# A change to a kernel

A Trainium2 kernel in Tile. Each change is traced through the code before it is run; then its result is given, and at the end why.

## The inputs

From the reference program:

~~~python
kernel_name = 'mk_seq_postln_d1_jaxref_r8_310f0e'
~~~

The reference program's inputs, by name, type and shape:

~~~text
L0_attn_x: float32 [16, 512, 128]
L0_attn_Wq: float32 [128, 128]
L0_attn_Wk: float32 [128, 128]
L0_attn_Wv: float32 [128, 128]
L0_attn_Wo: float32 [128, 128]
L0_attn_G1: float32 [128, 8]
L0_attn_G2: float32 [8, 128]
L0_attn_gamma: float32 [128]
L0_attn_beta: float32 [128]
L0_attn_theta: float32 [16, 1, 8]
L0_ffn_router_w: float32 [8, 128]
L0_ffn_rg: float32 [8, 128, 512]
L0_ffn_ru: float32 [8, 128, 512]
L0_ffn_rd: float32 [8, 512, 128]
L0_ffn_sg: float32 [128, 1024]
L0_ffn_su: float32 [128, 1024]
L0_ffn_sd: float32 [1024, 128]
~~~

## The kernel

This version passes the check below. Parts that the changes do not touch are left out, as marked.

~~~python
import math
from contextlib import ExitStack
import concourse.bass as bass
import concourse.tile as tile
from concourse import mybir
from concourse.bass import ds, ts
from concourse.masks import make_identity
from concourse._compat import with_exitstack
F32 = mybir.dt.float32
I32 = mybir.dt.int32
AF = mybir.ActivationFunctionType
ALU = mybir.AluOpType
AX = mybir.AxisListType
PSUM = bass.MemoryType.PSUM
DRAM = bass.MemoryType.DRAM
ORDERED = {mybir.EngineType.PE, mybir.EngineType.Activation, mybir.EngineType.DVE, mybir.EngineType.Pool}
P = 128
B, N, D = 16, 512, 128
NC = N // P
T = B * N
NT = T // P
E, CAP, IR, IS = 8, 1280, 512, 1024
NS = CAP // P
NSLOT = E * CAP
# ... lines 25 to 29 left out
C1 = 102944.0 / 2 ** 14
C2 = 2.0 * math.pi - C1
MAGIC = 1.5 * 2.0 ** 23
PI_BELOW = 3.141592
HALF = P // 2
# ... lines 35 to 55 left out
):
    nc = tc.nc
    outv = out.rearrange("(t p) d -> p t d", p=P)
    keep = ctx.enter_context(tc.tile_pool(name="keep", bufs=1))
    dram = ctx.enter_context(tc.tile_pool(name="dram", bufs=1, space=DRAM))
    small = ctx.enter_context(tc.tile_pool(name="small", bufs=4))
    hp = ctx.enter_context(tc.tile_pool(name="hid", bufs=3))
# ... lines 63 to 65 left out
    ident = keep.tile([P, P], F32, name="ident")
# ... lines 67 to 73 left out
    base = x1T.rearrange("p (t d) -> p t d", d=D)
# ... lines 75 to 77 left out
    count = keep.tile([P, E], F32, name="count")
# ... lines 79 to 82 left out
    def ln_stats(src, mv, n):
        st = small.tile([P, n, 6], F32, tag="st", name="st")
# ... lines 85 to 96 left out
        nc.scalar.activation(root, var, AF.Sqrt, bias=eps_col)
# ... lines 98 to 100 left out
    def shared_steps(b):
# ... lines 102 to 104 left out
        half = IS // P // 2
        def gate_half(i):
            if i % half == 0:
                h[i // half] = hp.tile([P, half, N], F32, tag="h", name=f"h_{b}_{i}")
# ... lines 109 to 118 left out
        def up_half(i):
            pool, tag = home["u"]
            pu = pool.tile([P, N], F32, tag=tag, name=f"pu_{b}_{i}")
            nc.tensor.matmul(pu, su_sb[:, ts(i, P)], seq, start=True, stop=True)
            nc.vector.tensor_tensor(h[i // half][:, i % half, :], h.pop(("s", i)), pu, ALU.mult)
            latest[0] = h[i // half][:, i % half, 0:1]
        def down_half(c, k):
            if k == 0:
                pool, tag = home["d"]
                h["d"] = pool.tile([P, D], F32, tag=tag, name=f"pd_{b}_{c}")
            pd = h["d"]
            for i in range(k * half, k * half + half):
                nc.tensor.matmul(
                    pd, h[k][:, i - k * half, ts(c, P)], sd_sb[:, i, :], start=(i == 0), stop=(i == IS // P - 1)
                )
            if k == 1:
                t = b * NC + c
                nc.vector.tensor_tensor(base[:, t, :], pd, x1[:, t, 0:D], ALU.add)
                done.add(t)
# ... lines 138 to 147 left out
    latest = [None]
    UP_NS, DOWN_NS = 860, 890
    def shared_order(seqs):
        steps, behind = [], []
        for b in seqs:
            up, down = shared_steps(b)
            steps += up[:4] + behind + up[4:]
            behind = down
        return steps + behind
    feed = shared_order(range(B))
    groups = [(0, 6), (6, 12), (12, 16)]
    with ExitStack() as ph:
        cst = ph.enter_context(tc.tile_pool(name="cst", bufs=1))
        wk1 = ph.enter_context(tc.tile_pool(name="wk1", bufs=1))
# ... lines 162 to 171 stand in the diff
            xts[b] = xT = wk2.tile([P, NC, P + HALF], F32, tag="xT", name=f"xT_{b}")
            nc.sync.dma_start(xT, xt[b])
        def load_x(b):
            xs[b] = x_sb = xp.tile([P, NC, D], F32, tag="x_sb", name=f"x_{b}")
            nc.sync.dma_start(x_sb, x[b].rearrange("(c p) d -> p c d", p=P))
        ordered = ExitStack()
        ordered.enter_context(tc.manual_schedule(engines=ORDERED))
        if True:
            th_row = cst.tile([1, D + HALF], F32, name="th_row")
            nc.scalar.dma_start(th_row, theta.unsqueeze(0))
            W = cst.tile([P, 512], F32, name="W")
            nc.scalar.dma_start(W, wqkv)
            g1t_sb = cst.tile([8, D], F32, name="g1t_sb")
            nc.sync.dma_start(g1t_sb, g1t)
            g2_sb = cst.tile([8, D], F32, name="g2_sb")
            nc.sync.dma_start(g2_sb, g2)
            xts[0] = wk2.tile([P, NC, P + HALF], F32, tag="xT", name="xT_0")
            nc.sync.dma_start(xts[0][:, 0:1], xt[0, :, 0:1])
            nc.sync.dma_start(xts[0][:, 1:], xt[0, :, 1:])
            ones = cst.tile([P, P], F32, name="ones")
            nc.vector.memset(ones, 1.0)
            zcol = cst.tile([P, 1], F32, name="zcol")
            nc.vector.memset(zcol, 0.0)
            half_pi = cst.tile([P, 1], F32, name="half_pi")
            nc.vector.memset(half_pi, math.pi / 2)
            by_turn = cst.tile([1, P], F32, name="by_turn")
            nc.vector.memset(by_turn, 1.0 / (2.0 * math.pi))
            warm = cst.tile([P, 1], F32, name="warm")
            nc.scalar.activation(warm, half_pi, AF.Silu)
            load_x(0)
            wo_sb = cst.tile([P, D], F32, name="wo_sb")
            rw_sb = cst.tile([P, 32], F32, name="rw_sb")
            nc.vector.memset(rw_sb, 0.0)
            gam = cst.tile([P, D], F32, name="gam")
            bet = cst.tile([P, D], F32, name="bet")
            load_xT(1)
            nc.sync.dma_start(wo_sb, wo)
            nc.sync.dma_start(rw_sb[:, 0:E], router_t)
            nc.sync.dma_start(gam, gamma.partition_broadcast(P))
            nc.sync.dma_start(bet, beta.partition_broadcast(P))
            load_x(1)
            posi = cst.tile([P, NC], I32, name="posi")
            nc.gpsimd.iota(posi, pattern=[[P, NC]], base=0, channel_multiplier=1)
            pos = cst.tile([P, 2, NC], F32, name="pos")
            nc.vector.tensor_copy(pos[:, 0, :], posi)
            posj = cst.tile([P, NC], I32, name="posj")
            for at, of in ((0, HALF), (HALF, 0)):
                nc.gpsimd.iota(posj[at : at + HALF, :], pattern=[[P, NC]], base=of, channel_multiplier=1)
# ... lines 220 to 229 stand in the diff
            pth = ps_w.tile([P, M], F32, tag="w", name="pth")
            nc.tensor.matmul(pth, ones[0:1, :], th_row, start=True, stop=True)
            ptu = ps_w.tile([P, M], F32, tag="w", name="ptu")
            nc.tensor.matmul(ptu, by_turn, th_row, start=True, stop=True)
            pg = ps_w.tile([P, D], F32, tag="w", name="pg12")
            nc.tensor.matmul(pg, g1t_sb, g2_sb, start=True, stop=True)
            cst_tok = cst.tile([P, NC, 2, 16, 2, 8], F32, name="cst_tok")
            scratch = hp.tile([P, 10, M], F32, tag="h", name="scratch")
            turns_of = wk1.tile([P, M], F32, tag="o", name="turns_of")
            th_sb = wk1.tile([P, M], F32, tag="w", name="th_sb")
            both = (slice(0, D), 0), (slice(D, M), 1)
            def linear(c, th):
                for m, order in both:
# ... lines 243 to 285 stand in the diff
            bmask = cst.tile([P, 64], F32, name="bmask")
            nc.gpsimd.memset(bmask, 1.0)
            same_head = bmask.rearrange("p (a i u d) -> p a i u d", i=2, u=2, d=8)
            nc.gpsimd.affine_select(
                same_head, same_head, pattern=[[-64, 2], [-16, 2], [-32, 2], [0, 8]], compare_op=ALU.is_ge, fill=0.0,
                base=0, channel_multiplier=1,
            )
            nc.gpsimd.affine_select(
                same_head, same_head, pattern=[[64, 2], [16, 2], [32, 2], [0, 8]], compare_op=ALU.is_ge, fill=0.0,
                base=15, channel_multiplier=-1,
            )
            for at in (0, HALF):
                rows = causal[at : at + HALF, :]
# ... lines 299 to 305 stand in the diff
            startrow = cst.tile([P, E], F32, name="startrow")
            goes_on = {}
            for n in sorted({(b1 - b0) * NC for b0, b1 in groups}):
                goes_on[n] = cst.tile([P, E, n + 1], F32, name=f"goes_on{n}")
            tri = cst.tile([P, P], F32, name="tri")
            toki = cst.tile([P, NT], I32, name="toki")
# ... lines 312 to 321 stand in the diff
            nc.gpsimd.affine_select(
# ... lines 323 to 475 stand in the diff
            po = ps_w.tile([P, NC, D], F32, tag="w", name=f"po_{b}")
            for c in range(NC):
                nc.tensor.matmul(po[:, c, :], oT[:, ts(c, P)], wo_sb, start=True, stop=True)
            nc.gpsimd.tensor_tensor(x_sb, x_sb, bet.unsqueeze(1).to_broadcast([P, NC, D]), ALU.add)
            yield
            o = wk1.tile([P, NC, D], F32, tag="o", name=f"o_{b}")
            nc.vector.scalar_tensor_tensor(o, gate, 1.0, po, ALU.add, ALU.mult)
            yield
            mv = small.tile([P, NC, 2], F32, tag="mv", name="mv")
            ln_stats(o, mv, NC)
            r = rstd_of(mv[:, :, 1], NC, LN_EPS)
            yield
            w = wk1.tile([P, NC, D], F32, tag="w", name=f"w_{b}")
            nb1 = small.tile([P, NC], F32, tag="nb1", name="nb1")
            nc.vector.scalar_tensor_tensor(nb1, mv[:, :, 0], -1.0, r, ALU.mult, ALU.mult)
            for c in range(NC):
                nc.scalar.activation(
                    w[:, c, :], o[:, c, :], AF.Identity, bias=nb1[:, c : c + 1], scale=r[:, c : c + 1]
# ... lines 494 to 497 left out
            nc.vector.tensor_tensor(w, w, gam.unsqueeze(1).to_broadcast([P, NC, D]), ALU.mult)
            nc.vector.tensor_tensor(w, w, x_sb, ALU.add)
# ... lines 500 to 506 left out
            nc.vector.scalar_tensor_tensor(nb, mv2[:, :, 0], -1.0, r2, ALU.mult, ALU.mult)
            def normed_rows(*chunks):
                for c in chunks:
                    nc.scalar.activation(
                        x1[:, b * NC + c, 0:D], w[:, c, :], AF.Identity, bias=nb[:, c : c + 1], scale=r2[:, c : c + 1]
                    )
            normed_rows(0, 1)
            sq = small.tile([P, NC], F32, tag="sq", name="sq")
            nc.vector.tensor_tensor(sq, r2, r2, ALU.mult)
            nc.vector.tensor_tensor(sq, sq, mv2[:, :, 1], ALU.mult)
            nc.vector.tensor_scalar(sq, sq, RMS_EPS, None, ALU.add)
            nc.gpsimd.tensor_tensor(rms[:, mine], sq, neghalf[:, :NC], ALU.pow)
            yield
            normed_rows(2, 3)
            yield
            px1 = ps_w.tile([P, N], F32, tag="w", name=f"px1_{b}")
# ... lines 523 to 528 stand in the diff
                nc.tensor.matmul(
                    plg[32 * c : 32 * c + 32, :], rw_sb, x1T[:, ds(b * N + c * P, P)], start=True, stop=True
                )
            lg = wk1.tile([P, P], F32, tag="lg", name=f"lg_{b}")
            nc.scalar.copy(lg, plg)
            yield
            yield
            plt = ps_w.tile([P, NC, 32], F32, tag="w", name=f"plt_{b}")
            nc.tensor.transpose(plt.rearrange("p c e -> p (c e)"), lg, ident)
            nc.vector.tensor_copy(logits[:, mine, :], plt[:, :, 0:E])
            normed.add(b)
        def route(b0, b1):
            t0, n = b0 * NC, (b1 - b0) * NC
            mine = slice(t0, t0 + n)
            def wide(name):
                return rp.tile([P, n, E], F32, tag=name, name=f"{name}_{b0}")
            def narrow(name):
                return rp.tile([P, n], F32, tag=name, name=f"{name}_{b0}")
            def by_token(t):
                return t.unsqueeze(2).to_broadcast([P, n, E])
            def by_expert(t):
                return t.unsqueeze(1).to_broadcast([P, n, E])
            prob = wide("prob")
            nc.vector.tensor_tensor(prob, logits[:, mine, :], by_token(rms[:, mine]), ALU.mult)
            yield
            top = narrow("top")
# ... lines 555 to 557 left out
            yield "exp"
            nc.scalar.activation(prob, prob, AF.Exp)
            yield "wait"
            tot = narrow("tot")
            nc.vector.tensor_reduce(tot, prob, AX.X, ALU.add)
# ... lines 563 to 565 left out
            nc.vector.tensor_tensor(prob, prob, by_token(tot), ALU.mult)
            yield
            nc.vector.scalar_tensor_tensor(prob, prob, FLT_MIN, prob, ALU.is_ge, ALU.mult)
            yield
            tops = rp.tile([P, 2, n], F32, tag="tops", name=f"tops_{b0}")
            hots = rp.tile([P, 2, n, E], F32, tag="hots", name=f"hots_{b0}")
# ... lines 572 to 590 left out
            both = narrow("both")
# ... lines 592 to 599 left out
            yield "wait"
# ... lines 601 to 604 left out
            tots = rp.tile([P, E, n + 1], F32, tag="tots", name=f"tots_{b0}")
            nc.scalar.copy(tots[:, :, 1:], pin[:, 1].rearrange("p t e -> p e t"))
            inside = rp.tile([P, n, E], F32, tag="sel", name=f"inside_{b0}")
            nc.scalar.copy(inside, pin[:, 0])
            nc.vector.tensor_copy(tots[:, :, 0], count)
            yield
            sums = rp.tile([P, E, n + 1], F32, tag="sums", name=f"sums_{b0}")
            nc.vector.tensor_tensor_scan(
                sums.rearrange("p e t -> p (e t)"), goes_on[n].rearrange("p e t -> p (e t)"),
                tots.rearrange("p e t -> p (e t)"), 0.0, ALU.mult, ALU.add,
            )
            yield
            rank = rp.tile([P, n, E], F32, tag="prob", name=f"rank_{b0}")
            nc.vector.tensor_tensor(rank, sums[:, :, :n].rearrange("p e t -> p t e"), inside, ALU.add)
            nc.vector.tensor_copy(count, sums[:, :, n])
            yield
            nc.vector.tensor_tensor(tmp, rank, by_expert(startrow), ALU.add)
            yield
            nc.vector.scalar_tensor_tensor(tmp, rank, float(CAP), tmp, ALU.is_lt, ALU.mult)
            yield
            nc.vector.tensor_tensor(hots, hots, tmp.unsqueeze(1).to_broadcast([P, 2, n, E]), ALU.mult)
            yield
            slot = rp.tile([P, 2, n], F32, tag="slot", name=f"slot_{b0}")
            nc.vector.tensor_reduce(slot, hots, AX.X, ALU.add)
            yield
            nc.vector.tensor_scalar(idx[:, :, mine], slot, float(NSLOT), None, ALU.add)
            scatters.extend((k, t) for t in range(t0, t0 + n) for k in range(2))
        def scatter(k, t):
            i = nc.gpsimd.indirect_dma_start(
                out=xg_dram[:, :],
                out_offset=bass.IndirectOffsetOnAxis(ap=idx[:, k, t : t + 1], axis=0),
                in_=x1[:, t, :],
                in_offset=None,
                bounds_check=NSLOT - 1,
                oob_is_err=False,
            )
            tc.declare_no_dep(i.ins, group="scatter", reason="rows of different slots")
            tc.add_to_no_dep_group("scatter", i.ins)
        beat = cst.tile([P, 1], F32, name="beat")
        def scatter_behind(column=None):
            if scatters:
                if column is not None:
# ... lines 647 to 652 stand in the diff
        def advance(gens, slot=None):
            for g in list(gens):
                if told.get(id(g)) == slot:
                    told[id(g)] = next(g, gens)
# ... lines 657 to 671 stand in the diff
                g = todo[0][1]
                if told.get(id(g)) not in (None, slot):
                    return
                r = told[id(g)] = next(g, todo)
                if r is todo:
                    todo.pop(0)
                    del told[id(g)]
                if r is not None:
                    return
        def stopped(*what):
            if todo and told.get(id(todo[0][1])) in what:
                told[id(todo[0][1])] = None
# ... lines 684 to 779 stand in the diff
                    fill(fills.pop(0))
                t += 1
        ordered.close()
    with ExitStack() as ph:
        wp = ph.enter_context(tc.tile_pool(name="wexp", bufs=2))
        ep = ph.enter_context(tc.tile_pool(name="eio", bufs=2))
        esp = ph.enter_context(tc.tile_pool(name="esil", bufs=3))
        yp = ph.enter_context(tc.tile_pool(name="yrow", bufs=6))
        gp = ph.enter_context(tc.tile_pool(name="gath", bufs=3))
        fp = ph.enter_context(tc.tile_pool(name="fin", bufs=3))
        ps_g = ph.enter_context(tc.tile_pool(name="ps_g", bufs=3, space=PSUM))
        ps_d = ph.enter_context(tc.tile_pool(name="ps_d", bufs=2, space=PSUM))
# ... lines 792 to 794 left out
        def load_expert(e):
# ... lines 796 to 801 left out
            xg = wp.tile([P, NS, R], F32, tag="xg", name=f"xg_{e}")
            nc.sync.dma_start(xg, xg_dram[ts(e, CAP), :].rearrange("(c p) d -> p c d", p=P))
            got[e] = rg_sb, ru_sb, rd_sb, xg
        xgTs, targets, taken = {}, {}, {}
        def clear_rows(e, o0, n):
            if o0 == 0:
                taken[e] = ok = ep.tile([P, 2, NS], I32, tag="ok", name=f"ok_{e}")
                nc.vector.tensor_scalar(ok[:, 0], slotno, count[:, e : e + 1], -1.0, ALU.is_lt, ALU.mult)
                nc.vector.tensor_scalar(ok[:, 1], slotno, count[:, e : e + 1], float(NOBODY), ALU.is_ge, ALU.mult)
            here = slice(o0 // P, (o0 + n) // P)
            rows = got[e][3][:, here, :].bitcast(I32)
            nc.vector.tensor_tensor(
                rows, rows, taken[e][:, 0, here].unsqueeze(2).to_broadcast([P, n // P, R]), ALU.bitwise_and
            )
        def turn_rows(e, o0, n):
            if o0 == 0:
                xgTs[e] = ep.tile([P, CAP], F32, tag="xgT", name=f"xgT_{e}")
            xg = got[e][3]
            pt = ps_d.tile([P, N], F32, tag="d", name=f"ept_{e}_{o0}")
# ... lines 821 to 823 left out
        def targets_of(e):
            xg = got[e][3]
            mine = float(E - e)
            second = ep.tile([P, NS], F32, tag="second", name=f"second_{e}")
            nc.vector.tensor_scalar(second, xg[:, :, D + 1], mine, None, ALU.not_equal)
            to = ep.tile([P, NS], I32, tag="to", name=f"to_{e}")
# ... lines 830 to 836 left out
        def back(e, h, o0, c):
            to, wt = targets[e]
            at = o0 // P + c
# ... lines 840 to 861 left out
        def add_up(b):
            for k in range(2):
                t0 = b * NC
                m = sum(t in done for t in range(t0, t0 + NC))
                for to, c0, c1 in ((base[:, :, :], 0, m), (x1[:, :, 0:D], m, NC)):
                    if c0 < c1:
                        rows = to[:, t0 + c0 : t0 + c1, :]
# ... lines 869 to 875 left out
        def finish_lot(lot):
# ... lines 877 to 885 left out
            at = begun
# ... lines 887 to 890 left out
            at = begun
# ... lines 892 to 903 left out
        with tc.manual_schedule(engines=ORDERED):
# ... lines 905 to 919 left out
            for e in range(E):
                rg_sb, ru_sb, rd_sb, _ = got[e]
# ... lines 922 to 952 left out
            while feed or ends:
                if feed:
                    _, _, f = feed.pop(0)
# ... lines 956 to 976 left out
def kernel(**inputs):
# ... lines 978 to 987 left out
    first = _np.concatenate([a["Wq"].reshape(D, 16, 8), no_gate, kv[:, :, 0].reshape(D, 16, 8)], axis=2)
# ... lines 989 to 1017 left out
~~~

## The check

Each version is built for the chip and then run in the instruction-level simulator with its race detector on. The run must end, and the outputs must be finite and agree with the reference within bounds. A version can fail by a data race, a semaphore race, a deadlock, NaN or inf, wrong values, a read of memory that it has not written, or a refusal by the build. The simulator fills memory that was never written with NaN and refuses most reads of bytes that still belong to an earlier tile. Tile gives a tile its slot at its first write; tiles of one tag take their slots in the order in which the code first writes them, while other ready work may be reordered; a deadlock over slots is found when the kernel is built.

## Change 1, to the kernel above

~~~diff
--- before.py
+++ after.py
@@ -162,10 +162,10 @@
         wk2 = ph.enter_context(tc.tile_pool(name="wk2", bufs=2))
         wk3 = ph.enter_context(tc.tile_pool(name="wk3", bufs=3))
         xp = ph.enter_context(tc.tile_pool(name="xp", bufs=4))
-        etp = ph.enter_context(tc.tile_pool(name="etp", bufs=8))
+        etp = ph.enter_context(tc.tile_pool(name="etp", bufs=4))
         rp = ph.enter_context(tc.tile_pool(name="route", bufs=1))
-        ps_e = ph.enter_context(tc.tile_pool(name="ps_e", bufs=4, space=PSUM))
-        ps_w = ph.enter_context(tc.tile_pool(name="ps_w", bufs=4, space=PSUM))
+        ps_q = ph.enter_context(tc.tile_pool(name="ps_q", bufs=1, space=PSUM))
+        ps_w = ph.enter_context(tc.tile_pool(name="ps_w", bufs=6, space=PSUM))
         home.update(g=(ps_w, "w"), u=(ps_w, "w"), d=(ps_w, "w"))
         xs, xts = {}, {}
         def load_xT(b):
@@ -220,10 +220,8 @@
             nc.vector.tensor_copy(pos[:, 1, :], posj)
             rowi = cst.tile([P, 1], I32, name="rowi")
             nc.gpsimd.iota(rowi, pattern=[[0, 1]], base=0, channel_multiplier=1)
-            NVP = 4
-            vpads = [cst.tile([P, 8, 2, 40], F32, name=f"vpad{i}") for i in range(NVP)]
-            for vp in vpads[:2]:
-                nc.gpsimd.memset(vp, 0.0)
+            vpads = [cst.tile([P, 2, 8, 2, 40], F32, name=f"vpad{i}") for i in range(2)]
+            nc.gpsimd.memset(vpads[0], 0.0)
             def nought(tile_, n):
                 nc.scalar.copy(tile_, zcol.to_broadcast([P, n]))
             M = D + HALF
@@ -243,43 +241,57 @@
                     nc.scalar.activation(
                         scratch[:, NC + c, m], th[:, m], AF.Copy, scale=pos[:, order, c : c + 1]
                     )
-            linear(0, pth)
-            linear(1, pth)
+            for c in range(2):
+                linear(c, pth)
             nc.scalar.copy(
                 W[:, 0:384].rearrange("p (h n) -> p h n", n=24)[:, :, 8:16], pg.rearrange("p (h d) -> p h d", d=8)
             )
             nc.scalar.copy(th_sb, pth)
-        def angles(c, turns):
-            a, k = scratch[:, c], scratch[:, 8 + c % 2]
-            for m, order in both:
-                nc.vector.tensor_scalar(a[:, m], turns[:, m], pos[:, order, c : c + 1], MAGIC, ALU.mult, ALU.add)
+            for c in range(2, NC):
+                linear(c, th_sb)
+        def angles(q, turns):
+            two = slice(2 * q, 2 * q + 2)
+            a, k = scratch[:, two], scratch[:, 8:10]
+            for c in range(2):
+                for m, order in both:
+                    nc.vector.tensor_scalar(
+                        a[:, c, m], turns[:, m], pos[:, order, 2 * q + c : 2 * q + c + 1], MAGIC, ALU.mult, ALU.add
+                    )
+            yield
             nc.vector.tensor_scalar(k, a, MAGIC, None, ALU.subtract)
-            nc.vector.scalar_tensor_tensor(a, k, -C1, scratch[:, NC + c], ALU.mult, ALU.add)
+            yield
+            nc.vector.scalar_tensor_tensor(
+                a, k, -C1, scratch[:, NC + 2 * q : NC + 2 * q + 2], ALU.mult, ALU.add
+            )
+            yield
             nc.vector.scalar_tensor_tensor(a, k, -C2, a, ALU.mult, ALU.add)
             nc.vector.tensor_scalar(k, a, -PI_BELOW, PI_BELOW, ALU.max, ALU.min)
+            yield
         def by_twos(heads):
             return heads.rearrange("p (a u i) s d -> p a u i s d", u=2, i=2)
-        def sines(c):
-            nc.scalar.activation(scratch[:, NC + c], scratch[:, c], AF.Abs)
-            for s, (from_, scale, bias) in enumerate(
-                [(scratch[:, NC + c], -1.0, half_pi), (scratch[:, 8 + c % 2], 1.0, 0.0)]
-            ):
+        def sines(q):
+            two = slice(2 * q, 2 * q + 2)
+            sizes = scratch[:, NC + 2 * q : NC + 2 * q + 2]
+            nc.scalar.activation(sizes, scratch[:, two], AF.Abs)
+            for s, (from_, scale, bias) in enumerate([(sizes, -1.0, half_pi), (scratch[:, 8:10], 1.0, 0.0)]):
                 nc.scalar.activation(
-                    cst_tok[:, c, 0, :, s, :], from_[:, 0:D].rearrange("p (h d) -> p h d", d=8), AF.Sin,
+                    cst_tok[:, two, 0, :, s, :], from_[:, :, 0:D].rearrange("p c (h d) -> p c h d", d=8), AF.Sin,
                     scale=scale, bias=bias,
                 )
-                nc.scalar.activation(
-                    by_twos(cst_tok[:, c, 1])[:, :, 1, :, s, :],
-                    from_[:, D:].rearrange("p (a i d) -> p a i d", i=2, d=8), AF.Sin, scale=scale, bias=bias,
-                )
-        def same(c):
-            to, of = (by_twos(cst_tok[:, c, a])[:, :, 0].rearrange("p a i s d -> p a (i s d)") for a in (1, 0))
-            nc.vector.tensor_copy(to, of)
+                for c in range(2):
+                    nc.scalar.activation(
+                        by_twos(cst_tok[:, 2 * q + c, 1])[:, :, 1, :, s, :],
+                        from_[:, c, D:].rearrange("p (a i d) -> p a i d", i=2, d=8), AF.Sin, scale=scale, bias=bias,
+                    )
+        def same(q):
+            for c in range(2 * q, 2 * q + 2):
+                to, of = (by_twos(cst_tok[:, c, a])[:, :, 0].rearrange("p a i s d -> p a (i s d)") for a in (1, 0))
+                nc.vector.tensor_copy(to, of)
         if True:
             causal = cst.tile([P, HALF], F32, name="causal")
-            angles(0, ptu)
+            for _ in angles(0, ptu):
+                pass
             nc.vector.tensor_copy(turns_of, ptu)
-            angles(1, turns_of)
             par = cst.tile([P, 2], F32, name="par")
             nc.gpsimd.tensor_tensor(causal[:, 0:1], scratch[:, 8, 0:1], zcol, ALU.mult)
             nc.gpsimd.memset(causal, 1.0)
@@ -299,7 +311,7 @@
                 nc.gpsimd.affine_select(
                     rows, rows, pattern=[[1, HALF]], compare_op=ALU.is_ge, fill=0.0, base=0, channel_multiplier=-1
                 )
-            nc.gpsimd.memset(vpads[2], 0.0)
+            nc.gpsimd.memset(vpads[1], 0.0)
             expi = cst.tile([P, E], I32, name="expi")
             expf = cst.tile([P, E], F32, name="expf")
             first = cst.tile([P, E], F32, name="first")
@@ -312,10 +324,6 @@
             sloti = cst.tile([P, NS], I32, name="sloti")
         def constants_of_routing():
             nc.gpsimd.iota(expi, pattern=[[1, E]], base=0, channel_multiplier=0)
-            nc.vector.tensor_copy(expf, expi)
-            nc.vector.tensor_scalar(first, expf, -1.0, float(E), ALU.mult, ALU.add)
-            nc.vector.tensor_scalar(startrow, expf, float(CAP), float(-NSLOT), ALU.mult, ALU.add)
-            nc.vector.memset(count, 0.0)
             for g in goes_on.values():
                 nc.gpsimd.memset(g, 1.0)
                 nc.gpsimd.memset(g[:, :, 0], 0.0)
@@ -323,153 +331,171 @@
                 tri, ones, pattern=[[1, P]], compare_op=ALU.is_gt, fill=0.0, base=0, channel_multiplier=-1
             )
             nc.gpsimd.iota(toki, pattern=[[P, NT]], base=0, channel_multiplier=1)
+            nc.gpsimd.iota(sloti, pattern=[[P, NS]], base=0, channel_multiplier=1)
+        def constants_as_numbers():
+            nc.vector.tensor_copy(expf, expi)
+            nc.vector.tensor_scalar(first, expf, -1.0, float(E), ALU.mult, ALU.add)
+            nc.vector.tensor_scalar(startrow, expf, float(CAP), float(-NSLOT), ALU.mult, ALU.add)
+            nc.vector.memset(count, 0.0)
             nc.vector.tensor_copy(x1[:, :, D], toki)
-            nc.gpsimd.iota(sloti, pattern=[[P, NS]], base=0, channel_multiplier=1)
             nc.vector.tensor_copy(slotno, sloti)
-        def beginning_done(t):
-            if t == 2:
-                constants_of_routing()
         y_rows = y_dram.rearrange("(p q r s) d -> q p r (s d)", p=P, r=2, s=N // D)
         def fill(i):
             nc.sync.dma_start(y_rows[i], zero.unsqueeze(1).to_broadcast([P, 2, N]))
         fills = list(range(2 * T * D // (P * 2 * N)))
-        hats, qkt, ets, mids, lasts, gates, oTs = {}, {}, {}, {}, {}, {}, {}
-        def project(t):
-            products(t)
-            squash(t)
-            gate(t)
-            spread(t)
-            if t == NC - 1:
-                sines(t)
-            turn(t)
+        hats, qkt, ets, states, gates, oTs = {}, {}, {}, {}, {}, {}
+        NP = NT // 2
+        both_chunks = slice(0, 2)
         pqs, qks = {}, {}
-        def products(t):
-            b, c = divmod(t, NC)
-            pqs[t] = pq = ps_w.tile([P, 16, 32], F32, tag="w", name=f"pq_{t}")
-            nc.tensor.matmul(
-                pq[:, :, 0:24], xts[b][:, c, 0:P], W[:, 0:384].rearrange("p (h n) -> p h n", n=24), start=True, stop=True
-            )
-            nc.tensor.matmul(
-                pq[:, :, 24:32], xts[b][:, c, HALF:], W[:, 384:].rearrange("p (h n) -> p h n", n=8), start=True, stop=True
-            )
-        def squash(t):
-            pq = pqs[t]
-            qks[t] = qk = wk2.tile([P, 2 * D], F32, tag="qk", name=f"qk_{t}")
-            nc.scalar.activation(qk[:, 0:D].rearrange("p (h d) -> p h d", d=8), pq[:, :, 0:8], AF.Silu)
+        def products(p):
+            b, q = divmod(p, 2)
+            pqs[p] = pq = ps_q.tile([P, 2, 16, 32], F32, tag="q", name=f"pq_{p}")
+            for c in range(2):
+                xT = xts[b][:, 2 * q + c]
+                nc.tensor.matmul(
+                    pq[:, c, :, 0:24], xT[:, 0:P], W[:, 0:384].rearrange("p (h n) -> p h n", n=24), start=True, stop=True
+                )
+                nc.tensor.matmul(
+                    pq[:, c, :, 24:32], xT[:, HALF:], W[:, 384:].rearrange("p (h n) -> p h n", n=8), start=True, stop=True
+                )
+        def squash(p, chunks=both_chunks):
+            pq = pqs[p][:, chunks]
+            if p not in qks:
+                qks[p] = wk1.tile([P, 2, 2 * D], F32, tag="qk", name=f"qk_{p}")
+            qk = qks[p][:, chunks]
+            nc.scalar.activation(qk[:, :, 0:D].rearrange("p c (h d) -> p c h d", d=8), pq[:, :, :, 0:8], AF.Silu)
             for u in range(2):
                 nc.scalar.activation(
-                    qk[:, D:].rearrange("p (a u i d) -> p a u i d", u=2, i=2, d=8)[:, :, u],
-                    pq[:, 0:8, 16 + 8 * u : 24 + 8 * u].rearrange("p (a i) d -> p a i d", i=2), AF.Silu,
+                    qk[:, :, D:].rearrange("p c (a u i d) -> p c a u i d", u=2, i=2, d=8)[:, :, :, u],
+                    pq[:, :, 0:8, 16 + 8 * u : 24 + 8 * u].rearrange("p c (a i) d -> p c a i d", i=2), AF.Silu,
                 )
-        def gate(t):
-            b, c = divmod(t, NC)
-            pq = pqs[t]
-            if c == 0:
+        def gate(p):
+            b, q = divmod(p, 2)
+            if q == 0:
                 gates[b] = wk2.tile([P, NC, D], F32, tag="gate", name=f"gate_{b}")
             nc.scalar.activation(
-                gates[b][:, c, :].rearrange("p (h d) -> p h d", d=8), pq[:, :, 8:16], AF.Tanh, scale=0.5
-            )
-        def spread(t):
-            pq = pqs[t]
-            vp, v = vpads[t % NVP], pq[:, 8:16, 16:32].rearrange("p k (u d) -> p k u d", u=2)
+                gates[b][:, 2 * q : 2 * q + 2, :].rearrange("p c (h d) -> p c h d", d=8), pqs[p][:, :, :, 8:16],
+                AF.Tanh, scale=0.5,
+            )
+        def spread(p):
+            vp, v = vpads[p % 2], pqs.pop(p)[:, :, 8:16, 16:32].rearrange("p c k (u d) -> p c k u d", u=2)
             for half in range(2):
                 mine = slice(HALF * half, HALF * half + HALF)
                 for u in range(2):
-                    nc.scalar.copy(vp[mine, :, half ^ u, 8 * u : 8 * u + 8], v[mine, :, u, :])
-        def turn(t):
-            c, qk = t % NC, qks.pop(t)
-            if t < NC:
-                same(t)
-            hats[t] = hat = wk2.tile([P, 2, 2 * D], F32, tag="hat", name=f"hat_{t}")
+                    nc.scalar.copy(vp[mine, :, :, half ^ u, 8 * u : 8 * u + 8], v[mine, :, :, u, :])
+        def turn(p, chunks=both_chunks):
+            q = p % 2
+            if p not in hats:
+                hats[p] = wk2.tile([P, 2, 2, 2 * D], F32, tag="hat", name=f"hat_{p}")
+            mine = slice(2 * q + chunks.start, 2 * q + chunks.stop)
             nc.vector.tensor_tensor(
-                hat.rearrange("p a (h s d) -> p (a h) s d", s=2, d=8),
-                qk.rearrange("p (h d) -> p h d", d=8).unsqueeze(2).to_broadcast([P, 32, 2, 8]),
-                cst_tok[:, c].rearrange("p a h s d -> p (a h) s d"),
+                hats[p][:, chunks].rearrange("p c a (h s d) -> p (c a h) s d", s=2, d=8),
+                qks[p][:, chunks].rearrange("p c (h d) -> p (c h) d", d=8).unsqueeze(2).to_broadcast(
+                    [P, 32 * (chunks.stop - chunks.start), 2, 8]
+                ),
+                cst_tok[:, mine].rearrange("p c a h s d -> p (c a h) s d"),
                 ALU.mult,
             )
-        def turn_over(t):
-            hat = hats[t]
-            pt = ps_w.tile([P, 2, 2, P], F32, tag="w", name=f"pt_{t}")
-            for a in range(2):
+        def turn_over(p):
+            hat = hats[p]
+            pk = ps_w.tile([P, 2, 2, P], F32, tag="w", name=f"pk_{p}")
+            pt = ps_w.tile([P, 2, 2, P], F32, tag="w", name=f"pt_{p}")
+            for to, a in ((pk, 1), (pt, 0)):
+                for c in range(2):
+                    for s in range(2):
+                        nc.tensor.transpose(to[:, c, s, :], hat[:, c, a, ts(s, P)], ident)
+            kT = wk1.tile([P, 2, 2, P], F32, tag="kT", name=f"kT_{p}")
+            nc.scalar.copy(kT, pk)
+            q2 = wk1.tile([P, 2, 2, 2, 2, HALF], F32, tag="q2", name=f"q2_{p}")
+            halves = pt.rearrange("p c s (h n) -> p (c s h) n", h=2)
+            for i in range(2):
+                nc.scalar.activation(
+                    q2.rearrange("p c s h i n -> p (c s h) i n")[:, :, i, :], halves, AF.Copy, scale=par[:, i : i + 1]
+                )
+            qT = wk2.tile([P, 2, 2, P], F32, tag="qT", name=f"qT_{p}")
+            nc.scalar.copy(qT, pt)
+            qkt[p] = (kT, q2, qT)
+        def remember(p):
+            q = p % 2
+            hat, vp = hats.pop(p), vpads[p % 2]
+            n = 4 if q == 0 else 3
+            pst = ps_w.tile([P, 4, 2, 64], F32, tag="w", name=f"pst_{p}")
+            for c in range(2):
                 for s in range(2):
-                    nc.tensor.transpose(pt[:, a, s, :], hat[:, a, ts(s, P)], ident)
-            kT = wk2.tile([P, 2, P], F32, tag="kT", name=f"kT_{t}")
-            nc.scalar.copy(kT, pt[:, 1])
-            q2 = wk2.tile([P, 2, 2, 2, HALF], F32, tag="q2", name=f"q2_{t}")
-            halves = pt[:, 0].rearrange("p a (h n) -> p a h n", h=2)
-            for i in range(2):
-                nc.scalar.activation(q2[:, :, :, i, :], halves, AF.Copy, scale=par[:, i : i + 1])
-            qT = wk3.tile([P, 2, P], F32, tag="qT", name=f"qT_{t}")
-            nc.scalar.copy(qT, pt[:, 0])
-            qkt[t] = (kT, q2, qT)
-        def remember(t):
-            b, c = divmod(t, NC)
-            hat, vp = hats.pop(t), vpads[t % NVP]
-            pst = [ps_w.tile([P, 2, 64], F32, tag="w", name=f"pst_{t}_{half}") for half in range(2)]
-            for s in range(2):
-                for i in range(4):
-                    for half in range(2 if c + 1 < NC else 1):
-                        rows = slice(HALF * (half ^ i % 2), HALF * (half ^ i % 2) + HALF)
-                        nc.tensor.matmul(
-                            pst[half][32 * i : 32 * i + 32, s, :], hat[rows, 1, ds(s * P + 32 * i, 32)],
-                            vp[rows, 4 * s : 4 * s + 4, half, 0:16], start=True, stop=True,
-                        )
-            mask = bmask.unsqueeze(1).to_broadcast([P, 2, 64])
-            state = lasts.get(t - 1) if c > 0 else None
-            for half, kept in enumerate((mids, lasts) if c + 1 < NC else (mids,)):
-                kept[t] = new = wk3.tile([P, 2, 64], F32, tag=f"state{half}", name=f"state_{t}_{half}")
-                add = new if state is None else wk2.tile([P, 2, 64], F32, tag=f"add{half}", name=f"add_{t}_{half}")
-                nc.vector.tensor_tensor(add, pst[half], mask, ALU.mult)
-                if state is not None:
-                    nc.gpsimd.tensor_tensor(new, state, add, ALU.add)
-                state = new
-        def energies(t):
-            kT, q2, _ = qkt[t]
-            pes = {(a, half): ps_e.tile([P, 2, 2, HALF], F32, tag="e", name=f"pe_{t}_{a}_{half}")
-                   for a in range(2) for half in range(2)}
-            for s in range(2):
-                for g in range(4):
-                    rows = slice(32 * g, 32 * g + 32)
-                    for k in range(2):
-                        mine = slice(HALF * k, HALF * k + HALF)
-                        half = k ^ g % 2
-                        nc.tensor.matmul(
-                            pes[g // 2, half][mine, s], kT[rows, s, mine], q2[rows, s, half],
-                            start=(s == 0), stop=(s == 1),
-                        )
-            ets[t] = {}
+                    for i in range(4):
+                        for half in range(min(n - 2 * c, 2)):
+                            rows = slice(HALF * (half ^ i % 2), HALF * (half ^ i % 2) + HALF)
+                            nc.tensor.matmul(
+                                pst[32 * i : 32 * i + 32, 2 * c + half, s, :], hat[rows, c, 1, ds(s * P + 32 * i, 32)],
+                                vp[rows, c, 4 * s : 4 * s + 4, half, 0:16], start=True, stop=True,
+                            )
+            states[p] = st = wk2.tile([P, 4, 2, 64], F32, tag="state", name=f"state_{p}")
+            nc.vector.tensor_tensor(
+                st[:, 0:n].rearrange("p h s v -> p (h s) v"), pst[:, 0:n].rearrange("p h s v -> p (h s) v"),
+                bmask.unsqueeze(1).to_broadcast([P, 2 * n, 64]), ALU.mult,
+            )
+        def sum_states(p):
+            q, st = p % 2, states[p]
+            if q > 0:
+                nc.gpsimd.tensor_tensor(st[:, 0], states[p - 1][:, 3], st[:, 0], ALU.add)
+            for h in range(1, 4 if q == 0 else 3):
+                nc.gpsimd.tensor_tensor(st[:, h], st[:, h - 1], st[:, h], ALU.add)
+        def energies(p):
+            kT, q2, _ = qkt[p]
+            pes = {(a, half): ps_w.tile([P, 2, 2, 2, HALF], F32, tag="w", name=f"pe_{p}_{a}_{half}")
+                   for half in range(2) for a in range(2)}
+            for c in range(2):
+                for s in range(2):
+                    for g in range(4):
+                        rows = slice(32 * g, 32 * g + 32)
+                        for k in range(2):
+                            mine = slice(HALF * k, HALF * k + HALF)
+                            half = k ^ g % 2
+                            nc.tensor.matmul(
+                                pes[g // 2, half][mine, c, s], kT[rows, c, s, mine], q2[rows, c, s, half],
+                                start=(c == 0 and s == 0), stop=(c == 1 and s == 1),
+                            )
+            ets[p] = {}
             for half in range(2):
                 for a in range(2):
-                    ets[t][a, half] = et = etp.tile([P, 2, 2, HALF], F32, tag="et", name=f"et_{t}_{a}_{half}")
+                    ets[p][a, half] = et = etp.tile([P, 2, 2, 2, HALF], F32, tag="et", name=f"et_{p}_{a}_{half}")
                     nc.vector.tensor_tensor(
-                        et.rearrange("p s i n -> p (s i) n"), pes[a, half].rearrange("p s i n -> p (s i) n"),
-                        causal.unsqueeze(1).to_broadcast([P, 4, HALF]), ALU.mult,
+                        et.rearrange("p c s i n -> p (c s i) n"), pes[a, half].rearrange("p c s i n -> p (c s i) n"),
+                        causal.unsqueeze(1).to_broadcast([P, 8, HALF]), ALU.mult,
                     )
-        def values(t):
-            b, c = divmod(t, NC)
-            et, vp = ets.pop(t), vpads[t % NVP].rearrange("p k h d -> p (k h d)")
-            _, _, qT = qkt.pop(t)
-            pout = ps_w.tile([P, P], F32, tag="w", name=f"pout_{t}")
-            for half in range(2):
-                cols = slice(HALF * half, HALF * half + HALF)
-                state = mids.pop(t) if half else lasts.pop(t - 1, None)
-                for g in (0, 2, 1, 3) if state is not None else ():
-                    s, a = divmod(g, 2)
-                    nc.tensor.matmul(
-                        pout[32 * g : 32 * g + 32, cols], state[:, s, ts(a, 32)], qT[:, s, cols],
-                        start=(half == 0), stop=False,
-                    )
-                for i in range(2):
-                    for g in (0, 2, 1, 3):
+        def values(p):
+            b, q = divmod(p, 2)
+            et = ets.pop(p)
+            _, _, qT = qkt.pop(p)
+            pout = ps_w.tile([P, 2, P], F32, tag="w", name=f"pout_{p}")
+            begun_ = False
+            for c in range(2):
+                vp = vpads[p % 2][:, c].rearrange("p k h d -> p (k h d)")
+                for half in range(2):
+                    cols = slice(HALF * half, HALF * half + HALF)
+                    h = 2 * c + half
+                    state = states[p][:, h - 1] if h > 0 else states[p - 1][:, 3] if q > 0 else None
+                    for g in (0, 2, 1, 3) if state is not None else ():
                         s, a = divmod(g, 2)
-                        at = 40 * (2 * (2 * g + i) + half) - 16 * i
                         nc.tensor.matmul(
-                            pout[32 * g : 32 * g + 32, cols], vp[:, at : at + 32], et[a, half][:, s, i, :],
-                            start=(c == 0 and half == 0 and i == 0), stop=(half == 1 and i == 1),
+                            pout[32 * g : 32 * g + 32, c, cols], state[:, s, ts(a, 32)], qT[:, c, s, cols],
+                            start=not begun_, stop=False,
                         )
-            if c == 0:
+                    begun_ = begun_ or state is not None
+                    for i in range(2):
+                        for g in (0, 2, 1, 3):
+                            s, a = divmod(g, 2)
+                            at = 40 * (2 * (2 * g + i) + half) - 16 * i
+                            nc.tensor.matmul(
+                                pout[32 * g : 32 * g + 32, c, cols], vp[:, at : at + 32], et[a, half][:, c, s, i, :],
+                                start=not begun_, stop=(h == 3 and i == 1),
+                            )
+                        begun_ = True
+            if q > 0:
+                states.pop(p - 1)
+            if q == 0:
                 oTs[b] = wk2.tile([P, N], F32, tag="oT", name=f"oT_{b}")
-            nc.scalar.copy(oTs[b][:, ts(c, P)], pout)
+            nc.scalar.copy(oTs[b][:, ts(q, 2 * P)], pout)
         def after(b):
             mine = slice(b * NC, b * NC + NC)
             oT, gate, x_sb = oTs.pop(b), gates.pop(b), xs.pop(b)
@@ -523,6 +549,7 @@
             for c in range(NC):
                 nc.tensor.transpose(px1[:, ts(c, P)], x1[:, b * NC + c, 0:D], ident)
             nc.scalar.copy(x1T[:, ts(b, N)], px1)
+            ready[b] = place[0] + 2
             yield "narrow"
             plg = ps_w.tile([P, P], F32, tag="w", name=f"plg_{b}")
             for c in range(NC):
@@ -647,6 +674,7 @@
                     nc.gpsimd.tensor_tensor(beat, column, neghalf[:, 0:1], ALU.mult)
                 scatter(*scatters.pop(0))
         scatters = []
+        place = [0]
         ready = {}
         turns, todo, told = [], [], {}
         normed = set()
@@ -657,15 +685,11 @@
                     if told[id(g)] is gens:
                         gens.remove(g)
                         del told[id(g)]
-        def shared(t, n=1):
-            ns = 0
-            for _ in range(n):
-                if feed and ready.get(feed[0][0], 10 ** 9) <= t:
-                    _, took, f = feed.pop(0)
-                    f()
-                    ns += took
-            return ns
-        def sprinkle(t, n, slot=None):
+        def shared():
+            place[0] += 1
+            if feed and ready.get(feed[0][0], 10 ** 9) <= place[0]:
+                feed.pop(0)[2]()
+        def sprinkle(n, slot=None):
             for _ in range(n):
                 if not todo or todo[0][0] not in normed:
                     return
@@ -684,96 +708,110 @@
                 return True
             return False
         if True:
+            rest = angles(1, turns_of)
             products(0)
-            products(1)
+            squash(0, slice(0, 1))
             sines(0)
-            squash(0)
+            squash(0, slice(1, 2))
+            next(rest)
+            same(0)
             turn(0)
             nc.vector.tensor_scalar(rowi, rowi, 16, None, ALU.bitwise_and)
             bitf = cst.tile([P, 1], F32, name="bitf")
             nc.vector.tensor_copy(bitf, rowi)
             nc.vector.tensor_scalar(par[:, 0:1], bitf, -1.0 / 16, 1.0, ALU.mult, ALU.add)
             nc.vector.tensor_scalar(par[:, 1:2], bitf, 1.0 / 16, None, ALU.mult)
-            nc.vector.memset(vpads[3], 0.0)
+            gate(0)
             spread(0)
-            gate(0)
-            linear(2, th_sb)
+            turn_over(0)
+            for _ in rest:
+                pass
+            products(1)
+            remember(0)
+            sum_states(0)
+            squash(1)
             sines(1)
-            turn_over(0)
-            angles(2, turns_of)
-            remember(0)
-            squash(1)
+            energies(0)
+            same(1)
             turn(1)
+            gate(1)
             spread(1)
-            gate(1)
-            energies(0)
-            products(2)
-            sines(2)
-            squash(2)
-            spread(2)
-            gate(2)
-            turn(2)
             turn_over(1)
-            remember(1)
-            linear(3, th_sb)
-            angles(3, turns_of)
             nc.vector.tensor_scalar(wo_sb, wo_sb, 0.5, None, ALU.mult)
-            for t in range(1, NT + 1):
-                coming, here, left = 0 <= t + 2 < NT, 0 <= t < NT, 0 <= t - 1 < NT
+            for p in range(1, NP + 1):
+                coming, here = p + 1 < NP, p < NP
                 stopped("wait")
                 if coming:
-                    if (t + 2) % NC == 0 and 2 <= (t + 2) // NC + 1 < B:
-                        load_xT((t + 2) // NC + 1)
-                        load_x((t + 2) // NC + 1)
-                    project(t + 2)
-                if t == 2:
+                    b, q = divmod(p + 1, 2)
+                    if q == 0 and 2 <= b + 1 < B:
+                        load_xT(b + 1)
+                        load_x(b + 1)
+                    products(p + 1)
+                    squash(p + 1)
+                    gate(p + 1)
+                if p == 1:
                     nc.sync.dma_start(sg_sb, sg)
                     nc.sync.dma_start(su_sb, su)
                     nc.sync.dma_start(sd_sb, sd.rearrange("(c p) d -> p c d", p=P))
-                shared(t)
-                sprinkle(t, 1)
-                if 0 <= t + 1 < NT:
-                    turn_over(t + 1)
-                shared(t)
+                shared()
+                if coming:
+                    turn(p + 1)
                 advance(turns)
+                sprinkle(2)
+                values(p - 1)
+                advance(turns, "narrow")
                 if here:
-                    energies(t)
-                if stopped("exp"):
-                    sprinkle(t, 1)
-                if left:
-                    values(t - 1)
-                if left:
-                    scatter_behind(oTs[(t - 1) // NC][:, ds((t - 1) % NC * P, 1)])
-                    scatter_behind()
-                if 0 <= t + 1 < NT:
-                    remember(t + 1)
-                advance(turns, "narrow")
-                advance(turns)
-                sprinkle(t, 3)
-                beginning_done(t)
-                if left and (t - 1) % NC == NC - 1:
-                    b = (t - 1) // NC
+                    remember(p)
+                    energies(p)
+                if coming:
+                    spread(p + 1)
+                scatter_behind(ets[p][0, 0][:, 0, 0, 0, 0:1] if here else latest[0])
+                scatter_behind()
+                if here:
+                    sum_states(p)
+                if p % 2 == 0:
+                    b = p // 2 - 1
                     turns.append(after(b))
-                    ready[b] = t + 7
                     for b0, b1 in groups:
                         if b == b1 - 1:
                             todo.append((b, route(b0, b1)))
-            t, over, waited = NT + 1, 12, 0
-            zero = vpads[0].rearrange("p a b d -> p (a b d)")[:, 0:N]
+                shared()
+                advance(turns)
+                sprinkle(2)
+                shared()
+                stopped("wait")
+                if coming:
+                    turn_over(p + 1)
+                advance(turns)
+                sprinkle(2)
+                if stopped("exp"):
+                    sprinkle(1)
+                shared()
+                if scatters:
+                    scatter_behind(latest[0])
+                    scatter_behind()
+                advance(turns)
+                sprinkle(2)
+                if p == 6:
+                    constants_of_routing()
+                if p == 7:
+                    constants_as_numbers()
+            t, over, waited = 1, 12, 0
+            zero = vpads[0].rearrange("p c a b d -> p (c a b d)")[:, 0:N]
             nought(zero, N)
             while turns or todo or scatters or fills or over:
                 if not (turns or todo or scatters or fills):
                     over -= 1
-                shared(t)
+                shared()
                 waited = waited + 1 if todo and told.get(id(todo[0][1])) == "wait" else 0
                 if waited > 3:
                     stopped("wait")
                 if stopped("exp"):
-                    sprinkle(t, 1)
+                    sprinkle(1)
                 if t % 2 == 0:
                     advance(turns, "narrow")
                     advance(turns)
-                sprinkle(t, 2 - t % 2)
+                sprinkle(2 - t % 2)
                 if t % 2 == 0:
                     scatter_behind(latest[0])
                 if t % 4 == 1 and fills:
~~~

### Trace

1. The diff, hunk by hunk.
 - Pools: `etp` goes from 8 to 4 buffers; `ps_e` and `ps_w` (4+4) become `ps_q` (1) and `ps_w` (6).
 - `vpads`: four [P,8,2,40] tiles become two [P,2,8,2,40] tiles, with memsets to match.
 - `angles`, `sines`, `same` work on a pair of chunks; `angles` becomes a generator; `linear(2)` and `linear(3)` move earlier.
 - Constants are split into `constants_of_routing` and `constants_as_numbers`.
 - `products` to `values` run on pairs p (NP = 32); `pst` becomes one tile [P,4,2,64]; `states` replaces `mids`/`lasts`; `pout` is [P,2,P].
 - `ready[b] = place[0] + 2`; `shared()` and `sprinkle(n)` lose t.
 - The driver is rewritten over p, and `zero` uses the new `vpads` shape.

2. PSUM space. `pq` is 2·16·32 = 1024 fp32, 4 KiB, two banks. `pk`, `pt`, `pst` and each `pe` are 512 fp32, one bank. 2 + 6 = 8 banks, exactly the number available. `pq[:, c]` lies in bank c, so each matmul stays in one bank.

3. SBUF. `etp` was 8·1 KiB and is 4·2 KiB. `vpads` is 10240 bytes either way; `qk`, `kT`, `q2` are equal; `hat` gains 4 KiB, `qT` 1 KiB, and the states lose 1 KiB. Net is about +4 KiB; the total cannot be formed from the printed lines.

4. Operand shapes. `turn`: out `p (c a h) s d` is [P,64,2,8]; c, a, h merge with strides 512, 256, 16. The `qk` view is [P,64,2,8] with a zero step, so three free dims. `squash` reads c, a, i, d with strides 512, 64, 32, 1; a and i merge, so three free dims. `halves` is [P,8,64] against `q2[:, :, i, :]`, also [P,8,64]. In `values`, the largest `at` is 40·15−16 = 584, and 616 ≤ 640. These close.

5. `scratch` has ten rows: 0:4 for a, 4:8 for `linear`, 8:10 for k. Could `angles(1)` overwrite k before `sines(0)`? `next(rest)` runs after `sines(0)` and writes only rows 2:4. The k write comes in `for _ in rest`, later still. `linear(2)` and `linear(3)` write 6 and 7 before their readers.

6. Single buffers. Could `ps_q` deadlock? `products(p + 1)` needs `pq` of p released; its last reader is `spread(p)`, traced one iteration earlier, or before the loop for p = 0 and 1. `qk` (one slot): `squash(p+1)` follows `turn(p)`. `kT` and `q2`: `turn_over(p+1)` follows `energies(p)`. `etp`: `energies(p)` follows `values(p-1)`. `vpads[(p+1)%2]` is rewritten by `spread(p+1)` after `values(p-1)` read it.

7. `ps_w` with long-lived tiles. `pd` stays open between two feed steps, and `energies` holds four banks at once. `po` is written in the second half of an iteration and read by the following `advance` there, before the next `energies`. With an open `pd` and a routing `pin`, the count is 1 + 1 + 4 = 6. This just fits; some routing lines are left out.

8. Accumulation flags in `values`. q = 0: `begun_` is False through h = 0, i = 0, so each quadrant's first matmul has start=True; afterwards clear bits make new columns overwrite and then accumulate. q = 1: the state matmuls start each quadrant. `states[p-1][:, 3]` exists because n = 4 when q = 0. K is 128 in all of these, so there is one row tile.

9. `energies`. In `pes[a, half]`, g = 2a writes partitions 64·half, and g = 2a+1 writes the other 64, since `half = k ^ g % 2`. Row tiles differ by g, but each bank × quadrant meets only one of them. Start at c = s = 0 clears its own quadrants only, and the other columns then overwrite.

10. `remember`. Does `pst` keep the same property? The lines are `rows = slice(HALF * (half ^ i % 2), ...)` and an output of `pst[32 * i : 32 * i + 32, 2 * c + half, s, :]`. First trip, p = 0, c = 0, s = 0, i = 0. half = 0 contracts partitions 0:64 into quadrant 0, columns 0:64 of the tile. half = 1 contracts partitions 64:128 into quadrant 0, columns 128:192. Both lie in the same 2 KiB bank and the same quadrant. For i = 1 the order is 64:128, then 0:64, both into quadrant 1.

11. Is there something between the two matmuls? They are consecutive in the `half` loop, have disjoint row groups (K = 64), and share no read-after-write dependence that would make TensorE wait. The Trainium skill's PSUM page says different row tiles may not access one bank at the same time, and that two such writes into one bank × quadrant raise a collision; software must order them. Queue order gives the start, not separation, and Tile gives two TensorE writes queue order only, which is not enough across row tiles. In the removed code, `pst[half]` was two tiles, thus two banks, so in each bank quadrant i met only row tile `half ^ i % 2`. That separation is gone.

12. Middle and last trips. p = 15 (q = 1, n = 3): c = 0 has both halves, so the same pairs arise; c = 1 has half 0 only, yet it follows c = 0's row tiles in the same bank. p = 31 is the same. Every `remember` call carries the pattern, starting before the loop.

13. Remaining places. `constants_as_numbers` at p = 7 writes `count`, `startrow` and `x1[:, :, D]`; the first route is queued at p = 12. `zero` takes 512 of 1280 columns. `scatter_behind` at p = 32 uses `latest[0]`, set by earlier shared steps. These close.

14. Weighing. Slot lifetimes and flags hold where printed; the tight bank count and SBUF growth are lesser doubts. The fault met first is in `remember(0)`: two row tiles writing one bank × quadrant with nothing between them. The forecast is a PSUM bank conflict, subject to the detector treating adjacent row tiles as concurrent.

Verdict before the run: it fails with a data race (chance of passing: 23 in 100).

### Result

The version failed with a data race.

~~~text
PsumBankConflict: PSUM bank conflict (core 0): PE WRITE(pst_0_282) and the earlier PE WRITE(pst_0_282) both use PSUM bank 4, partitions 0-31, and nothing orders them: the earlier instruction is PE instruction #20 and engine PE is only synchronized with PE instructions through #7. PSUM collision: two Tensor Engine matmuls from different row tiles (stationary operands at SBUF partitions 0 and 64, tiling mode 64x32) write the same PSUM bank quadrant (partitions 0-31 and 0-31) without ordering. The PE array runs different row tiles of one tiling mode concurrently; on trn2 this is NRT error 1004 (PSUM_COLLISION) at 4 or more fp32 columns per matmul and silently wrong sums at 1-2 columns.
Prior Instruction I-283 :  PE Matmult out=[dt.float32@pst_0_282_set:[[512, 32], [1, 64]]] in=[dt.float32@vpad0_165_set:[[1280, 64], [80, 4], [1, 16]], dt.float32@hat_0_243_set+256:[[1024, 64], [1, 32]]] start_tensor_calc=True stop_tensor_calc=True tile_size=(64, 32) tile_position=(0, 0) 
Current Instruction I-284 :  PE Matmult out=[dt.float32@pst_0_282_set+128:[[512, 32], [1, 64]]] in=[dt.float32@vpad0_165_set+81960:[[1280, 64], [80, 4], [1, 16]], dt.float32@hat_0_243_set+65792:[[1024, 64], [1, 32]]] start_tensor_calc=True stop_tensor_calc=True tile_size=(64, 32) tile_position=(64, 0) 
~~~

## Trying a fix

Steps 10 and 11 found this: I-283 and I-284 are `remember(0)`'s first two matmuls, row tiles 0 and 64, both in bank 4, partitions 0-31. One PSUM tile per `half` restores a fixed row tile, `half ^ i % 2`, for each bank quadrant, across both chunks.

~~~diff
--- before.py
+++ after.py
@@ -420,5 +420,5 @@
             hat, vp = hats.pop(p), vpads[p % 2]
             n = 4 if q == 0 else 3
-            pst = ps_w.tile([P, 4, 2, 64], F32, tag="w", name=f"pst_{p}")
+            pst = [ps_w.tile([P, 2, 2, 64], F32, tag="w", name=f"pst_{p}_{half}") for half in range(2)]
             for c in range(2):
                 for s in range(2):
@@ -427,12 +427,14 @@
                             rows = slice(HALF * (half ^ i % 2), HALF * (half ^ i % 2) + HALF)
                             nc.tensor.matmul(
-                                pst[32 * i : 32 * i + 32, 2 * c + half, s, :], hat[rows, c, 1, ds(s * P + 32 * i, 32)],
+                                pst[half][32 * i : 32 * i + 32, c, s, :], hat[rows, c, 1, ds(s * P + 32 * i, 32)],
                                 vp[rows, c, 4 * s : 4 * s + 4, half, 0:16], start=True, stop=True,
                             )
             states[p] = st = wk2.tile([P, 4, 2, 64], F32, tag="state", name=f"state_{p}")
-            nc.vector.tensor_tensor(
-                st[:, 0:n].rearrange("p h s v -> p (h s) v"), pst[:, 0:n].rearrange("p h s v -> p (h s) v"),
-                bmask.unsqueeze(1).to_broadcast([P, 2 * n, 64]), ALU.mult,
-            )
+            for half in range(2):
+                m = (n + 1 - half) // 2
+                nc.vector.tensor_tensor(
+                    st.rearrange("p (c h) s v -> p h c s v", h=2)[:, half, 0:m], pst[half][:, 0:m],
+                    bmask.unsqueeze(1).unsqueeze(1).to_broadcast([P, m, 2, 64]), ALU.mult,
+                )
         def sum_states(p):
             q, st = p % 2, states[p]
~~~

Each `pst` tile fills a bank of its own, and there quadrant i meets one row tile only. For n = 3 the masked copies take 2 and 1 chunks, so nothing unwritten is read. `remember` holds two of the six slots instead of one, still below the four of `energies`, and DVE frees both before them. The double broadcast and a later fault that this one hid are the remaining risks. Chance of passing: 82 in 100.

The patched version passed the check.

The patched version passed; it was not run on a chip. The patch cures the fault. It gives up the single tile and single masked multiply of `pst`: `remember` now takes two slots and two DVE instructions. "Each `pst` tile fills a bank of its own" is false: 256 fp32 are 1 KiB, padded to a 2 KiB bank. "DVE frees both before them" is not ensured either: with six slots, `energies` may start in the other four.

## Why change 1 failed

The rule is on the Trainium skill's PSUM page: different row tiles may not use one PSUM bank at the same time, and software must order them. The collision it reports, like the one in the message, is of two row tiles in one bank × quadrant. Disjoint columns do not help. Before the change, `pst_{t}_{half}` was two tiles, so each bank quadrant met one row tile.

A chip would be harmed: the page reports error 1004 at 4 or more columns, and each matmul here writes 64.

The trace in hindsight. The forecast was right. Steps 10 and 11 decided it, and both hold.

Step 7 counts `pin` and `pd` from partly left-out lines, and step 3 says its total cannot be formed. That the program reached the simulator settles slot deadlock and space for the failing version. The patched version, with the same pools and one more `ps_w` tile in each `remember`, passed, so the doubts weighed in steps 5 to 9 did not show there. No second fault was named.

To carry over. When matmuls with K below 128 have their outputs merged into one PSUM tile, list for each bank and 32-partition quadrant which stationary start partitions write it; more than one row tile of one tiling mode there needs an ordering beyond queue order, or separate banks or quadrants, even when the columns are disjoint.
